# A change to a kernel

A Trainium2 kernel in raw Bass. Each change is traced through the code before it is run; then its result is given, and at the end why.

## The inputs

From the reference program:

~~~python
kernel_name = 'mk_decoder_preln_d2_seqx_r4_6285e4'
~~~

The reference program's inputs, by name, type and shape:

~~~text
x: float32 [2, 512, 256]
ctx_512: float32 [2, 1024, 128]
L0_attn_Wq: float32 [256, 1024]
L0_attn_Wk: float32 [256, 1024]
L0_attn_Wv: float32 [256, 1024]
L0_attn_Wo: float32 [1024, 256]
L0_attn_bo: float32 [256]
L0_attn_P: float32 [64, 64]
L0_xattn_Wk: float32 [256, 256]
L0_xattn_bk: float32 [256]
L0_xattn_Wq: float32 [256, 256]
L0_xattn_bq: float32 [256]
L0_xattn_Wv: float32 [256, 256]
L0_xattn_bv: float32 [256]
L0_xattn_Wck: float32 [128, 256]
L0_xattn_bck: float32 [256]
L0_xattn_Wcq: float32 [256, 256]
L0_xattn_bcq: float32 [256]
L0_xattn_Wcv: float32 [128, 256]
L0_xattn_bcv: float32 [256]
L0_xattn_Wp: float32 [256, 256]
L0_xattn_bp: float32 [256]
L0_ffn_Wr: float32 [256, 8]
L0_ffn_br: float32 [8]
L0_ffn_W1: float32 [8, 256, 1024]
L0_ffn_b1: float32 [8, 1024]
L0_ffn_W2: float32 [8, 1024, 256]
L0_ffn_b2: float32 [8, 256]
L1_attn_W_qkv: float32 [768, 256]
L1_attn_W_o: float32 [256, 256]
L1_attn_log_gamma: float32 [16]
L1_xattn_ln1_g: float32 [256]
L1_xattn_ln1_b: float32 [256]
L1_xattn_ln2_g: float32 [256]
L1_xattn_ln2_b: float32 [256]
L1_xattn_a1_wq: float32 [16, 256, 32]
L1_xattn_a1_wk: float32 [16, 256, 32]
L1_xattn_a1_wv: float32 [16, 256, 32]
L1_xattn_a1_li1_w: float32 [512, 256]
L1_xattn_a1_li1_b: float32 [256]
L1_xattn_a1_lnx_g: float32 [256]
L1_xattn_a1_lnx_b: float32 [256]
L1_xattn_a1_lny_g: float32 [256]
L1_xattn_a1_lny_b: float32 [256]
L1_xattn_a1_ln3_g: float32 [256]
L1_xattn_a1_ln3_b: float32 [256]
L1_xattn_a1_li2_w: float32 [256, 1024]
L1_xattn_a1_li2_b: float32 [1024]
L1_xattn_a1_li3_w: float32 [1024, 256]
L1_xattn_a1_li3_b: float32 [256]
L1_xattn_a2_wq: float32 [16, 256, 32]
L1_xattn_a2_wk: float32 [16, 128, 32]
L1_xattn_a2_wv: float32 [16, 128, 32]
L1_xattn_a2_li1_w: float32 [512, 256]
L1_xattn_a2_li1_b: float32 [256]
L1_xattn_a2_lnx_g: float32 [256]
L1_xattn_a2_lnx_b: float32 [256]
L1_xattn_a2_lny_g: float32 [128]
L1_xattn_a2_lny_b: float32 [128]
L1_xattn_a2_ln3_g: float32 [256]
L1_xattn_a2_ln3_b: float32 [256]
L1_xattn_a2_li2_w: float32 [256, 1024]
L1_xattn_a2_li2_b: float32 [1024]
L1_xattn_a2_li3_w: float32 [1024, 256]
L1_xattn_a2_li3_b: float32 [256]
L1_ffn_w_router: float32 [256, 4]
L1_ffn_w_v: float32 [4, 256, 2048]
L1_ffn_w_proj: float32 [4, 1024, 256]
~~~

## The kernel

This version passes the check below. Parts that the changes do not touch are left out, as marked.

~~~python
from contextlib import ExitStack
import numpy as np
import concourse.bass as bass
from concourse import mybir
F32 = mybir.dt.float32
BF16 = mybir.dt.bfloat16
U32 = mybir.dt.uint32
I32 = mybir.dt.int32
ALU = mybir.AluOpType
ACT = mybir.ActivationFunctionType
AX = mybir.AxisListType
P = 128
B, S, D = 2, 512, 256
T = B * S
NC = T // P
SC = S // P
FC = D // P
MEM, CW = 1024, 128
TM = B * MEM
MC = TM // P
H = 16
LN_EPS = 1e-5
PH, PM = 64, 64
PAIRS = H * PH // P
DN = PH ** -0.25
KEPS = 1e-4
E0, HID = 8, 1024
CAP = -(-12 * T // (10 * E0))
E1 = 4
HC = HID // P
NEG = -1e30
BANK = 512
LEAD = 0.5
class Lane:
    def __init__(self, name, sem):
        self.name, self.sem, self.count, self.items, self.seen = name, sem, 0, [], {}
    def wait(self, *tickets):
        for t in tickets:
            if t is None:
                continue
            if isinstance(t, list):
                self.wait(*t)
                continue
            sem, value = t
            if self.seen.get(id(sem), 0) < value:
                self.seen[id(sem)] = value
                self.items.append(lambda e, s=sem, v=value: e.wait_ge(s, v))
    def do(self, make, *tickets, tick=True):
        self.wait(*tickets)
        if not tick:
            self.items.append(lambda e: make(e))
            return None
        self.count += 1
        self.items.append(lambda e: make(e).then_inc(self.sem, 1))
        return (self.sem, self.count)
    def last(self):
        return (self.sem, self.count) if self.count else None
class Arrival:
    def __init__(self, sem):
        self.sem, self.count = sem, 0
    def dma(self, lane, out, in_, *tickets):
        lane.wait(*tickets)
        self.count += 16
        lane.items.append(lambda e: e.dma_start(out, in_).then_inc(self.sem, 16))
        return (self.sem, self.count)
class Slot:
    def __init__(self, at):
        self.at, self.free = at, []
class Ring:
    def __init__(self, slots):
        self.slots, self.n = [Slot(s) for s in slots], 0
    def next(self):
        s = self.slots[self.n % len(self.slots)]
        self.n += 1
        return s
class Program:
    def __init__(self, nc, ctx, a, out, stages):
        self.nc, self.ctx, self.a, self.out = nc, ctx, a, out
        self.nsem = 0
        self.pe, self.act, self.dve, self.pool, self.sp = (
            Lane(n, self.sem("s_" + n)) for n in ("pe", "act", "dve", "pool", "sp"))
        self.lanes = [self.pe, self.act, self.dve, self.pool]
        self.arrivals = []
        self.ps = ctx.enter_context(nc.psum_tensor("psum", [P, 8, BANK], F32))
        self.banks = Ring(range(8))
        self.stages = stages
        self.build()
    def sem(self, name):
        self.nsem += 1
        return self.ctx.enter_context(self.nc.semaphore(name))
    def arrival(self, name):
        s = Arrival(self.sem("d_" + name))
        self.arrivals.append(s)
        return s
    def sb(self, name, shape, dt=F32, ctx=None):
        return (ctx or self.ctx).enter_context(self.nc.sbuf_tensor(name, shape, dt))
    def fence(self, *tickets):
        last = [l.last() for l in self.lanes]
        for l in self.lanes + [self.sp]:
            l.wait(*last, *tickets)
    def chain(self, out, terms, *tickets, tick=True):
        self.pe.wait(*tickets)
        for i, (l, r) in enumerate(terms):
            end = i == len(terms) - 1
            t = self.pe.do(lambda e, l=l, r=r, i=i, end=end: e.matmul(out, l, r, start=i == 0, stop=end),
                           tick=tick and end)
        return t
    def V(self, make, *tickets):
        return self.dve.do(make, *tickets)
    def A(self, make, *tickets):
        return self.act.do(make, *tickets)
    def G(self, make, *tickets):
        return self.pool.do(make, self.pool.last(), *tickets)
    def copy(self, lane, out, in_, *tickets):
        if lane is self.act:
            return lane.do(lambda e: e.activation(out, in_, ACT.Copy), *tickets)
        return lane.do(lambda e: e.tensor_copy(out, in_), *tickets)
    def constants(self):
# ... lines 119 to 148 left out
        done = []
# ... lines 150 to 169 left out
    def feature_copy(self, dst):
        def emit(f, n, view, t):
            lane = self.act if (f + n) % 2 == 0 else self.dve
            return self.copy(lane, dst[:, f, n * BANK:(n + 1) * BANK], view, t)
        return emit
# ... lines 175 to 199 left out
    def norm_x(self):
        done = self.normalize(self.x, self.xn, NC, D, self.x_ready, f"x{self.nsem}")
        t = self.to_features(self.xn, D, NC, done, self.feature_copy(self.xnT))
        self.xn_ready = done
        self.xnT_ready = t
    def performer(self):
        a, ps = self.a, self.ps
        with ExitStack() as mem:
# ... lines 208 to 217 left out
            gm = sb("gm", [P, 4])
            headT = Ring([sb(f"hT{i}", [P, T]) for i in range(2)])
            sq = Ring([sb(f"sq{i}", [P, T]) for i in range(2)])
            qp = Ring([sb(f"qp{i}", [P, NC, P]) for i in range(3)])
            qpT = Ring([sb(f"qpT{i}", [P, T]) for i in range(2)])
            vv = Ring([sb(f"v{i}", [P, NC, 2, PH + 1]) for i in range(2)])
            rden = Ring([sb(f"rd{i}", [P, 2, 2]) for i in range(4)])
            qmx = Ring([sb(f"qmx{i}", [P, NC, 2]) for i in range(2)])
            bd = Ring([sb(f"bd{i}", [P, 2, PH + 1]) for i in range(4)])
            loads = {}
            for n, tile, src in (("k", wk, "L0_attn_Wk"), ("q", wq, "L0_attn_Wq"), ("v", wv, "L0_attn_Wv")):
# ... lines 229 to 236 left out
            for j in range(2):
                t_h = self.G(lambda e, j=j: e.memset(half[64 * j:64 * j + 64, j:j + 1], 0.5 * DN * DN), t_h)
            for s in bd.slots:
                s.free = [self.G(lambda e, s=s: e.memset(s.at[:, :, :], 0.0))]
            for s in vv.slots:
                s.free = [self.G(lambda e, s=s: e.memset(s.at[:, :, :, PH:PH + 1], 1.0))]
            bank = self.banks.next()
# ... lines 244 to 251 left out
            def head_projection(w, pair, t_w):
                hT, s2 = headT.next(), sq.next()
                t_hT, t_sq = [], []
                for n in range(T // BANK):
# ... lines 256 to 258 left out
                    cols = slice(n * BANK, (n + 1) * BANK)
                    t1 = self.A(lambda e, b=bank.at, cols=cols: e.activation(hT.at[:, cols], ps[:, b, :], ACT.Copy), t, hT.free)
                    t2 = self.A(lambda e, b=bank.at, cols=cols: e.activation(s2.at[:, cols], ps[:, b, :], ACT.Square), t, s2.free)
                    bank.free = [t2]
# ... lines 263 to 286 left out
            t_kd, t_kp, queries, values, outputs = [], {}, {}, {}, {}
            def keys(projection):
                pair = projection[0]
                res, t_d = head_features(projection, 1)
                for n, (bank, t) in enumerate(res):
                    t1 = self.V(lambda e, b=bank.at, i=2 * pair + n: e.tensor_reduce(kmax[:, i:i + 1], ps[:, b, :], AX.X, ALU.max), t)
                    t2 = self.A(lambda e, b=bank.at, n=n: e.activation(
                        kdd[:, pair, 4 * n:4 * n + 4, :], ps[:, b, :].rearrange("p (c m) -> p c m", c=4), ACT.Copy), t, t1)
                    bank.free = [t2]
                t_kd.append([t2, t_d])
                return t1
            def key_exp(pair):
                kv = heads_of(kdd[:, pair, :, :])
                kb = diag[:, 1, pair, :, :].rearrange("p c h -> p (c h)")
                t = self.V(lambda e: e.tensor_scalar(kb, kb, gm[:, 2:3], None, ALU.add), t_gm, t_kd[pair])
                t = self.V(lambda e: e.scalar_tensor_tensor(
                    kv, kv, DN, kb.unsqueeze(2).broadcast_to([P, 2 * NC, PM]), ALU.mult, ALU.subtract), t)
                t = self.A(lambda e: e.activation(kdd[:, pair, :, :], kdd[:, pair, :, :], ACT.Exp), t)
                t_kp[pair] = self.G(lambda e: e.tensor_scalar(kdd[:, pair, :, :], kdd[:, pair, :, :], KEPS, None, ALU.add), t)
# ... lines 306 to 325 left out
            def value_projection(pair):
                v = vv.next()
                t_v = []
                for n in range(2):
# ... lines 330 to 335 left out
                    t = self.A(lambda e, n=n, b=bank.at: e.activation(
                        v.at[:, 4 * n:4 * n + 4, :, 0:PH], ps[:, b, :].rearrange("p (c h m) -> p c h m", c=4, h=2), ACT.Copy), t, v.free)
                    bank.free = [t]
                    t_v.append(t)
                values[pair] = v, t_v
            def contexts(pair):
                v, t_v = values[pair]
                bank = self.banks.next()
                W = 2 * (PH + 1)
                for b in range(B):
                    t = self.chain(ps[:, bank.at, b * W:(b + 1) * W],
                                   [(kdd[:, pair, c, :], v.at[:, c, :, :].rearrange("p h m -> p (h m)")) for c in range(SC * b, SC * b + SC)],
                                   bank.free, t_kp[pair], t_v, tick=b == B - 1)
                v.free = [t]
# ... lines 350 to 359 left out
            def turn_queries(pair):
                q, t_qp = queries[pair]
                qT = qpT.next()
                t_qT = self.to_features(q.at, P, NC, [t_qp] * NC, lambda f, n, view, t: self.copy(
                    self.act if n else self.dve, qT.at[:, n * BANK:(n + 1) * BANK], view, t, qT.free))
                q.free = list(t_qT)
                return qT, t_qT
            def output(pair, blks, t_b, qT, t_qT):
                y = queries[pair][0]
                ready = []
                for n in range(NC // 2):
                    bank = self.banks.next()
                    view = ps[:, bank.at, 0:4 * (PH + 1)].rearrange("p (c h m) -> p c h m", c=2, h=2)
                    blk = blks[2 * n // SC]
                    for k in range(2):
                        c = 2 * n + k
# ... lines 376 to 389 left out
            def turn_output(pair):
                y, ready = outputs[pair]
                yT = kdd[:, pair, :, :].rearrange("p c m -> p (c m)")
                t = self.to_features(y.at, P, NC, ready, lambda f, n, view, t: self.copy(
                    self.act if n else self.dve, yT[:, n * BANK:(n + 1) * BANK], view, t))
                y.free = list(t)
                t_y.extend(t)
            ahead = head_projection(wk, 0, loads["k"])
            for pair in range(PAIRS):
                now = ahead
                ahead = head_projection(wk, pair + 1, loads["k"]) if pair + 1 < PAIRS else head_projection(wq, 0, loads["q"])
                t_mx = keys(now)
            value_projection(0)
            t = self.V(lambda e: e.tensor_reduce(gm[:, 0:1], kmax[:, :], AX.X, ALU.max), t_mx)
# ... lines 404 to 441 left out
        at, views = 0, {}
# ... lines 443 to 451 left out
        bank.free = [t]
# ... lines 453 to 455 left out
    def scratch(self, name, feats, tokens):
        return self.nc.dram_tensor("scratch_" + name, (3, feats, tokens), BF16).ap()
    def parts_out(self, mem, tag):
        self.sent = 0
        return Ring([(self.sb(f"{tag}_t{i}", [P, BANK], F32, mem), self.sb(f"{tag}_p{i}", [P, 3, BANK], BF16, mem),
                      self.arrival(f"{tag}_w{i}")) for i in range(4)])
    def send_parts(self, ring, view, bias, t, dram, f, n):
        slot = ring.next()
        rest, parts, arr = slot.at
        if bias is None:
            t = self.A(lambda e: e.activation(parts[:, 0, :], view, ACT.Copy), t, slot.free)
            t_read = self.V(lambda e: e.tensor_tensor(rest[:, :], view, parts[:, 0, :], ALU.subtract), t)
        else:
            t = self.A(lambda e: e.activation(parts[:, 0, :], view, ACT.Identity, bias=bias), t, slot.free)
            t_read = self.V(lambda e: e.scalar_tensor_tensor(rest[:, :], view, bias, parts[:, 0, :], ALU.add, ALU.subtract), t)
        t = self.A(lambda e: e.activation(parts[:, 1, :], rest[:, :], ACT.Copy), t_read)
        lane = self.G if self.sent % 2 else self.V
        self.sent += 1
        t = lane(lambda e: e.tensor_tensor(parts[:, 2, :], rest[:, :], parts[:, 1, :], ALU.subtract), t)
        t = arr.dma(self.sp, dram[:, f * P:(f + 1) * P, n * BANK:(n + 1) * BANK].rearrange("s p t -> p s t"), parts[:, :, :], t)
        slot.free = [t]
        return t, t_read
    def project_parts(self, ring, w, fs, rhs, t_w, t_in, bias, dram, tokens, feats):
        done = {}
        for n in range(tokens // BANK):
            for m in range(feats // P):
                bank = self.banks.next()
                t = self.chain(self.ps[:, bank.at, :], [(w[:, f, m * P:(m + 1) * P], rhs(f, n)) for f in range(fs)],
                               bank.free, t_w, t_in)
                done[m, n], t_read = self.send_parts(ring, self.ps[:, bank.at, :], None if bias is None else bias[:, m:m + 1], t, dram, m, n)
                bank.free = [t_read]
        return done
    def attend(self, tag, jobs, d, scale, mem, kmax, softmax=True, nbuf=3):
        ps, pe = self.ps, self.pe
        spec = self.PARTS16 if d == 16 else self.PARTS32
        sets = []
        for i in range(nbuf):
            qs = [self.sb(f"{tag}_qs{i}{u}", [P, 4, S], BF16, mem) for u in range(len(spec))]
            ks = [self.sb(f"{tag}_ks{i}{u}", [P, 4, kmax], BF16, mem) for u in range(len(spec))]
            nm = self.sb(f"{tag}_nm{i}", [P, 4, 4], F32, mem)
            nt = self.sb(f"{tag}_nt{i}", [P, 4, 4], F32, mem)
            np_ = self.sb(f"{tag}_np{i}", [P, 4, 4, 3], BF16, mem)
            nmT = self.sb(f"{tag}_nmT{i}", [12, S], BF16, mem)
            st = dict(qs=qs, ks=ks, nm=nm, nt=nt, np=np_, nmT=nmT, arr=self.arrival(f"{tag}_l{i}"), arm=self.arrival(f"{tag}_m{i}"),
                      free=[], t_one=None)
            if softmax:
                for u, (pairs, row) in enumerate(spec):
                    if row is not None:
                        st["t_one"] = self.G(lambda e, k=ks[u], row=row: e.memset(k[row:row + 3, :, :], 1.0))
            sets.append(st)
        def settle(job, t_end):
            r = raws.next()
            t_raw = self.A(lambda e: e.activation(r.at[:, :], ps[:, 6, :], ACT.Copy), t_end, r.free)
            acc.free = [t_raw]
            if not softmax:
                r.free = [job["done"](job, r.at, t_raw, None, None)]
                return
            dn, t_dn = r, t_raw
            if d == 32:
                dn = dens.next()
                t_dn = self.A(lambda e: e.activation(dn.at[:, :], ps[:, 7, :], ACT.Copy), t_end, dn.free)
                acc.free = [t_dn]
            yield
            pr = pairs_ring.next()
            for i in range(SC):
                t = self.chain(ps[:, pr.at, 4 * i:4 * i + 4], [(dn.at[:, i * P:(i + 1) * P], pick[:, :])], t_dn, t_pick, pr.free, tick=i == SC - 1)
            rc = rec.next()
            small, wide = rc.at
            t_rc = self.V(lambda e: e.reciprocal(small[:, :], ps[:, pr.at, 0:4 * SC]), t, rc.free)
            pr.free = [t_rc]
            t_rc = self.V(lambda e: e.tensor_copy(wide[:, :, :], small[:, :].unsqueeze(2).broadcast_to([P, 4 * SC, 32])), t_rc)
            if dn is not r:
                dn.free = [t]
            yield
            pb = pairs_ring.next()
            for i in range(SC):
                t = self.chain(ps[:, pb.at, i * P:(i + 1) * P],
                               [(wide[:, 4 * i:4 * i + 4, :].rearrange("p h r -> p (h r)"), self.ident[:, :])], t_rc, pb.free, tick=i == SC - 1)
            rc.free = [t]
            t = job["done"](job, r.at, t_raw, ps[:, pb.at, :], t)
            pb.free, r.free = [t], [t]
        def load(n):
            job, st = jobs[n], sets[n % nbuf]
            arr = st["arr"]
            self.sp.wait(st["free"], job["ready"])
            for u, (pairs, row) in enumerate(spec):
                for i, (qp, kp) in enumerate(pairs):
                    for (dram, first), part, tile, width in ((job["q"], qp, st["qs"][u], S), (job["k"], kp, st["ks"][u], job["keys"])):
                        src = dram[part, job["rows"]:job["rows"] + 4 * d, first:first + width].rearrange("(h i) t -> i h t", h=4)
                        t = arr.dma(self.sp, tile[i * d:(i + 1) * d, :, 0:width], src)
            st["loaded"] = t
        def pass1(n):
            job, st = jobs[n], sets[n % nbuf]
            pairs = spec[0][0]
            K = len(pairs) * d
            q, k = st["qs"][0], st["ks"][0]
            t_r = None
            for i in range(SC):
                if job["mode"] == "causal":
                    for jj in range(2):
                        pr = pairs_ring.next()
                        N = (i + 1) * P
                        for j in range(2):
                            h = 2 * jj + j
                            pe.do(lambda e, h=h, b=pr.at + j, i=i, N=N: e.matmul(
                                ps[:, b, 0:N], q[0:K, h, i * P:(i + 1) * P], k[0:K, h, 0:N], start=True, stop=False),
                                pr.free, st["loaded"], tick=False)
                            t = pe.do(lambda e, b=pr.at + j, i=i, N=N: e.matmul(
                                ps[:, b, N - P:N], self.identb[:, :], self.mask_qk[:, :], start=False, stop=True),
                                self.t_const, tick=j == 1)
                        t_r = self.V(lambda e, b=pr.at, i=i, jj=jj, N=N: e.tensor_reduce(
                            st["nm"][:, i, 2 * jj:2 * jj + 2], ps[:, b:b + 2, 0:N], AX.X, ALU.max, negate=True), t, st.get("nm_free"))
                        pr.free = [t_r]
                        yield
                elif job["keys"] == S:
                    for jj in range(2):
                        pr = pairs_ring.next()
                        for j in range(2):
                            t = pe.do(lambda e, h=2 * jj + j, b=pr.at + j, i=i: e.matmul(
                                ps[:, b, :], q[0:K, h, i * P:(i + 1) * P], k[0:K, h, 0:S], start=True, stop=True),
                                pr.free, st["loaded"], tick=j == 1)
                        t_r = self.V(lambda e, b=pr.at, i=i, jj=jj: e.tensor_reduce(
                            st["nm"][:, i, 2 * jj:2 * jj + 2], ps[:, b:b + 2, :], AX.X, ALU.max, negate=True), t, st.get("nm_free"))
                        pr.free = [t_r]
                        yield
                else:
                    for h in range(4):
                        pr = pairs_ring.next()
                        for j in range(2):
                            t = pe.do(lambda e, h=h, j=j, b=pr.at + j, i=i: e.matmul(
                                ps[:, b, :], q[0:K, h, i * P:(i + 1) * P], k[0:K, h, j * S:(j + 1) * S], start=True, stop=True),
                                pr.free, st["loaded"], tick=j == 1)
                        t_r = self.V(lambda e, b=pr.at, i=i, h=h: e.tensor_reduce(
                            st["nm"][:, i, h:h + 1], ps[:, b:b + 2, :], AX.XY, ALU.max, negate=True), t, st.get("nm_free"))
                        pr.free = [t_r]
                        yield
            nm, nt, np_, nmT = st["nm"], st["nt"], st["np"], st["nmT"]
            t = self.V(lambda e: e.tensor_copy(np_[:, :, :, 0], nm[:, :, :]), t_r, st.get("np_free"))
            t = self.V(lambda e: e.tensor_tensor(nt[:, :, :], nm[:, :, :], np_[:, :, :, 0], ALU.subtract), t)
            t = self.V(lambda e: e.tensor_copy(np_[:, :, :, 1], nt[:, :, :]), t)
            t = self.V(lambda e: e.tensor_tensor(np_[:, :, :, 2], nt[:, :, :], np_[:, :, :, 1], ALU.subtract), t)
            st["nm_free"] = t
            pr = pairs_ring.next()
            view = ps[0:12, pr.at, 0:S // 2].bitcast(BF16)
            for i in range(SC):
                t2 = pe.do(lambda e, i=i: e.transpose(view[:, i * P:(i + 1) * P], np_[:, i, :, :].rearrange("p h s -> p (h s)"),
                                                     self.identb[:, :]), t, pr.free, self.t_const, tick=i == SC - 1)
            st["np_free"] = t2
            t = self.V(lambda e: e.tensor_copy(nmT[:, :], view), t2, st.get("nmT_free"))
            pr.free = [t]
            u = len(spec) - 1
            row = spec[u][1]
            for h in range(4):
                t3 = st["arm"].dma(self.sp, st["qs"][u][row:row + 3, h, :], nmT[3 * h:3 * h + 3, :], t)
            st["maxed"] = st["nmT_free"] = t3
            yield
        def pass2(n):
            job, st = jobs[n], sets[n % nbuf]
            chunks = job["keys"] // P
            order = list(range(chunks))[::-1] if job["mode"] == "upper" else list(range(chunks))
            late = []
            first = [True]
            def values(c, jj, w, wd, t, t_wd, last):
                start = c == order[0]
                lo, hi = (c * P, S) if job["mode"] == "causal" else (0, c * P) if job["mode"] == "upper" else (0, S)
                heads = [(j, 2 * jj + j) for j in range(2)]
                if hi > lo:
                    for j, h in heads:
                        t1 = pe.do(lambda e, j=j, h=h: e.matmul(
                            ps[32 * h:32 * h + 32, 6, lo:hi], job["v"](c, h), w.at[:, j, lo:hi], start=start,
                            stop=last and wd is None), t, acc.free, job["v_ready"], tick=j == 1)
                if softmax and d == 32:
                    for j, h in heads:
                        o = 32 * ((h + 2) % 4)
                        t1 = pe.do(lambda e, j=j, o=o: e.matmul(
                            ps[o:o + 32, 7, :], self.ones[:, 0:32], w.at[:, j, :], start=start, stop=last), t, acc.free, tick=j == 1)
                w.free = [t1]
                if wd is not None:
                    for j, h in heads:
                        t1 = pe.do(lambda e, j=j, h=h: e.matmul(
                            ps[32 * h:32 * h + 32, 6, c * P:(c + 1) * P], job["v"](c, h), wd.at[:, j, :], start=False, stop=last),
                            t_wd, job["v_ready"], tick=j == 1)
                    wd.free = [t1]
                return t1
            for c in order:
                lo = c * P if job["mode"] == "causal" else 0
                for jj in range(2):
                    pr = pairs_ring.next()
                    for j in range(2):
                        h = 2 * jj + j
                        out = ps[:, pr.at + j, lo:S]
                        pe.wait(pr.free, st["loaded"], st["maxed"] if softmax else None, st["t_one"])
                        for u, (pairs, row) in enumerate(spec):
                            K = len(pairs) * d + (3 if softmax and row is not None else 0)
                            end = u == len(spec) - 1 and job["mode"] != "causal" or (u == len(spec) - 1 and not softmax)
                            t = pe.do(lambda e, u=u, K=K, h=h, c=c, out=out, lo=lo, end=end: e.matmul(
                                out, st["ks"][u][0:K, h, c * P:(c + 1) * P], st["qs"][u][0:K, h, lo:S], start=u == 0, stop=end),
                                tick=end and j == 1)
                        if job["mode"] == "causal" and softmax:
                            t = pe.do(lambda e, b=pr.at + j, lo=lo: e.matmul(
                                ps[:, b, lo:lo + P], self.identb[:, :], self.mask_kq[:, :], start=False, stop=True), tick=j == 1)
                    w = wts.next()
                    if softmax:
                        t = self.A(lambda e, w=w, b=pr.at, lo=lo: e.activation(w.at[:, :, lo:S], ps[:, b:b + 2, lo:S], ACT.Exp, scale=scale),
                                   t, w.free)
                    else:
                        t = self.V(lambda e, w=w, b=pr.at, lo=lo, jj=jj: e.tensor_tensor(
                            w.at[:, :, lo:S], ps[:, b:b + 2, lo:S], job["decay"](jj, S - lo), ALU.mult), t, w.free, job["decay_ready"])
                    pr.free = [t]
                    wd, t_wd = None, None
                    if job["mode"] == "upper":
                        wd = wds.next()
                        t_wd = self.G(lambda e, wd=wd, w=w, c=c: e.affine_select(
                            out=wd.at[:, :, :], in_=w.at[:, :, c * P:(c + 1) * P], compare_op=ALU.is_gt, fill=0.0, base=0,
                            pattern=[[0, 2], [-1, P]], channel_multiplier=1), t, wd.free)
                    late.append((c, jj, w, wd, t, t_wd, c == order[-1]))
                    if len(late) > (1 if d == 32 else 2):
                        for _ in range(1 if d == 32 else 2):
                            values(*late.pop(0))
                    yield
            while late:
                t_end = values(*late.pop(0))
            st["free"] = [t_end]
            job["end"] = t_end
        yield
        for n in range(min(nbuf - 1, len(jobs))):
            load(n)
        yield
        pairs_ring = Ring([0, 2, 4])
        for i, s in enumerate(pairs_ring.slots):
            s.free = self.banks.slots[2 * i].free + self.banks.slots[2 * i + 1].free
        acc = Slot(6)
        acc.free = self.banks.slots[6].free + self.banks.slots[7].free
        items = lambda m: (2 * SC if jobs[m]["keys"] == S else 4 * SC) + 1
        maxima, given = {}, {}
        def give(m, share):
            if not softmax or m >= len(jobs):
                return
            if m not in maxima:
                maxima[m], given[m] = pass1(m), 0
            while given[m] < items(m) and given[m] < items(m) * share:
                next(maxima[m], None)
                given[m] += 1
        give(0, 1)
        if nbuf > 2:
            give(1, LEAD)
        yield
        wts = Ring([self.sb(f"{tag}_w{i}", [P, 2, S], F32, mem) for i in range(4 if d == 32 else 5)])
        if jobs[0]["mode"] == "upper":
            wds = Ring([self.sb(f"{tag}_wd{i}", [P, 2, P], F32, mem) for i in range(3)])
        raws = Ring([self.sb(f"{tag}_raw{i}", [P, S], F32, mem) for i in range(2)])
        if softmax:
            off, turn = (16, 0) if d == 16 else (0, 2)
            pick = self.sb(f"{tag}_pick", [P, 4], F32, mem)
            t = self.G(lambda e: e.memset(pick[:, :], 0.0))
            t_pick = self.G(lambda e: e.affine_select(out=pick[:, 0:4 - turn], in_=pick[:, 0:4 - turn], compare_op=ALU.not_equal, fill=1.0,
                                                      base=-off - 32 * turn, pattern=[[-32, 4 - turn]], channel_multiplier=1), t)
            if turn:
                t_pick = self.G(lambda e: e.affine_select(out=pick[:, turn:4], in_=pick[:, turn:4], compare_op=ALU.not_equal, fill=1.0,
                                                          base=-off, pattern=[[-32, turn]], channel_multiplier=1), t_pick)
            rec = Ring([(self.sb(f"{tag}_rec{i}", [P, SC * 4], F32, mem), self.sb(f"{tag}_rex{i}", [P, SC * 4, 32], F32, mem)) for i in range(2)])
            dens = raws if d == 16 else Ring([self.sb(f"{tag}_den{i}", [P, S], F32, mem) for i in range(2)])
        settling = iter(())
        for n, job in enumerate(jobs):
            if n + nbuf - 1 < len(jobs):
                load(n + nbuf - 1)
            steps = 2 * job["keys"] // P
            for k, _ in enumerate(pass2(n)):
                if k >= 1:
                    next(settling, None)
                now = (k + 1) / steps
                if nbuf > 2:
                    give(n + 1, now + LEAD)
                    give(n + 2, now - (1 - LEAD))
                else:
                    give(n + 1, (k + 1 - 3) / (0.72 * steps - 3))
            for _ in settling:
                pass
            give(n + 1, 1)
            settling = settle(job, job["end"])
            next(settling, None)
        for _ in settling:
            pass
        for i, s in enumerate(pairs_ring.slots):
            self.banks.slots[2 * i].free = list(s.free)
            self.banks.slots[2 * i + 1].free = list(s.free)
        for i in (6, 7):
            self.banks.slots[i].free = list(acc.free)
    def context(self):
        with ExitStack() as mem:
            ctx = self.sb("ctx", [P, MC, CW], F32, mem)
            src = self.a["ctx_512"].rearrange("b (c p) d -> p (b c) d", p=P)
            t_c = self.arrival("ctx").dma(self.sp, ctx[:, :, :], src)
            self.ctxT_ready = self.to_features(ctx, CW, MC, [t_c] * MC, lambda f, n, view, t: self.copy(
                self.act if n % 2 else self.dve, self.ctxT[:, n * BANK:(n + 1) * BANK], view, t))
            self.fence()
    def cross_attention(self):
        a, ps = self.a, self.ps
        self.context()
        with ExitStack() as mem:
            sb = lambda n, s, dt=F32: self.sb("xa_" + n, s, dt, mem)
            W = {}
            tW = {}
            for n, rows in (("Wq", FC), ("Wk", FC), ("Wcq", FC), ("Wck", 1), ("Wv", FC), ("Wcv", 1)):
                W[n] = sb(n, [P, rows, D])
                tW[n] = self.arrival("xa" + n).dma(self.sp, W[n][:, :, :], a["L0_xattn_" + n].rearrange("(f p) n -> p f n", p=P))
            bcol, t_bc = self.columns(mem, "xab", ["L0_xattn_" + n for n in ("bq", "bk", "bcq", "bck")])
            brow = sb("brow", [P, 3, D])
            abr = self.arrival("xabr")
            for i, n in enumerate(("bv", "bcv", "bp")):
                t_br = abr.dma(self.sp, brow[:, i, :], a["L0_xattn_" + n].partition_broadcast(P))
            dh = D // H
            wp = sb("wp", [P, 4, D])
            t_wz = self.G(lambda e: e.memset(wp[:, :, :], 0.0))
            awp = self.arrival("xawp")
            for h in range(4):
                t_wp = awp.dma(self.sp, wp[32 * h:32 * h + dh, :, :], a["L0_xattn_Wp"].rearrange("(g h i) n -> h i g n", g=4, h=4)[h], t_wz)
            v = sb("v", [P, NC, H, 32])
# ... lines 774 to 777 left out
            dq, dk, dcq, dck = (self.scratch("xa" + n, D, w) for n, w in (("q", T), ("k", T), ("cq", T), ("ck", TM)))
            jobs = []
            attention = self.attend("xa", jobs, dh, dh ** -0.5, mem, MEM)
            next(attention)
            with ExitStack() as tmp:
# ... lines 783 to 789 left out
                t_y = []
                def done(job, raw, t_raw, rden, t_rden):
                    b, g = job["b"], job["g"]
                    y = yT[:, g, b * S:(b + 1) * S]
                    if not job["cross"]:
                        t_self[b, g] = self.V(lambda e: e.tensor_tensor(y, raw[:, :], rden, ALU.mult), t_rden)
                        return t_self[b, g]
                    q = yc.next()
                    t2 = self.V(lambda e: e.tensor_tensor(q.at[:, :], raw[:, :], rden, ALU.mult), t_rden, q.free)
                    t3 = self.G(lambda e: e.tensor_tensor(y, y, q.at[:, :], ALU.add), t2, t_self[b, g])
                    q.free = [t3]
                    t_y.append(t3)
                    return t2
                def jobs_of(cross):
                    out = []
                    for b in range(B):
                        for g in range(4):
# ... lines 807 to 809 left out
                            out.append(dict(q=((dcq if cross else dq), b * S), k=((dck, b * MEM) if cross else (dk, b * S)), rows=rows,
                                            keys=MEM if cross else S, mode="full" if cross else "causal", b=b, g=g, cross=cross,
                                            v=(lambda c, h, b=b, g=g: vc[:, b * MC // B + c, 4 * g + h, :]) if cross else
                                              (lambda c, h, b=b, g=g: v[:, b * SC + c, 4 * g + h, :]),
                                            v_ready=t_vc if cross else t_v,
                                            ready=[(r_cq if cross else r_q)[m, b]] + [(r_ck if cross else r_k)[m, n] for n in kn],
# ... lines 816 to 818 left out
                r_ck = self.project_parts(ring, W["Wck"], 1, cT, tW["Wck"], self.ctxT_ready, bcol["L0_xattn_bck"], dck, TM, D)
                jobs += jobs_of(False) + jobs_of(True)
                next(attention)
                for c in range(NC):
# ... lines 823 to 842 left out
                next(attention)
                self.fence(*[s.free for s in ring.slots])
            yT = sb("yT", [P, 4, T])
            yc = Ring([sb(f"yc{i}", [P, S]) for i in range(2)])
            for _ in attention:
                pass
# ... lines 849 to 857 left out
        ps = self.ps
# ... lines 859 to 874 left out
        bank.free = [t]
# ... lines 876 to 888 left out
    def moe(self):
        a, ps = self.a, self.ps
        SLOTS = E0 * CAP
        NR = -(-SLOTS // P)
        with ExitStack() as mem:
# ... lines 894 to 901 left out
            t_b2 = self.arrival("mob2").dma(self.sp, b2[:, :], a["L0_ffn_b2"].rearrange("e d -> (e d)").unsqueeze(0))
            wring = Ring([(sb(f"w1_{i}", [P, FC, HID]), sb(f"w2_{i}", [P, HC, D]), self.arrival(f"mow{i}")) for i in range(4)])
            zero = sb("zero", [P, D])
            t_zero = self.G(lambda e: e.memset(zero[:, :], 0.0))
            xg = self.nc.dram_tensor("scratch_xg", (SLOTS + 2 * T, D), F32).ap()
            yo = self.nc.dram_tensor("scratch_yo", (SLOTS + 1, D), F32).ap()
# ... lines 908 to 912 left out
            def load(e):
                slot = wring.next()
                w1, w2, arr = slot.at
                arr.dma(self.sp, w1[:, :, :], a["L0_ffn_W1"][e].rearrange("(f p) n -> p f n", p=P), slot.free)
                t = arr.dma(self.sp, w2[:, :, :], a["L0_ffn_W2"][e].rearrange("(f p) n -> p f n", p=P))
                weights[e] = (slot, w1, w2, t)
# ... lines 919 to 926 left out
            before = sb("before", [P, P])
# ... lines 928 to 931 left out
            G = sb("G", [P, NC, E0])
# ... lines 933 to 941 left out
            K = 7
# ... lines 943 to 973 left out
            W = 2 * E0
# ... lines 975 to 1007 left out
            for c in range(NC):
                for k in range(2):
                    sc.count += 16
                    self.pool.items.append(lambda e, c=c, k=k: e.indirect_dma_start(
                        xg, bass.IndirectOffsetOnAxis(ap=to[:, k, c:c + 1], axis=0), self.xn[:, c, :], None).then_inc(sc.sem, 16))
            t_sc = (sc.sem, sc.count)
# ... lines 1014 to 1022 left out
            for f in range(FC):
                for r0 in range(0, NR, 4):
                    bank = self.banks.next()
                    rs = list(range(r0, min(NR, r0 + 4)))
                    for r in rs:
                        m = P if r < full else rest
# ... lines 1029 to 1034 left out
                    t_g.append(t1)
            hT = Ring([sb(f"hT{i}", [P, HC, CAP]) for i in range(2)])
            os_ = Ring([(sb(f"o{i}", [P, 2, D]), self.arrival(f"moo{i}")) for i in range(2)])
            t_done = []
            for x in range(E0):
# ... lines 1040 to 1055 left out
                ot, oarr = o.at
                for r, (lo, n) in enumerate(((0, P), (P, CAP - P))):
                    bank = self.banks.next()
                    t = self.chain(ps[0:n, bank.at, 0:D], [(h.at[:, m, lo:lo + n], w2[:, m, :]) for m in range(HC)] +
                                   [(self.ones[0:1, 0:n], b2[0:1, x * D:(x + 1) * D])], bank.free, t_h, t_b2, self.t_ones)
                    t1 = self.V(lambda e, n=n, r=r, b=bank.at, ot=ot: e.tensor_copy(ot[0:n, r, :], ps[0:n, b, 0:D]), t, o.free)
                    bank.free = [t1]
                    t2 = oarr.dma(self.sp, yo[x * CAP + lo:x * CAP + lo + n, :], ot[0:n, r, :], t1)
                    if r == 0:
                        first = t2
# ... lines 1066 to 1070 left out
            ga = [self.arrival(f"moga{i}") for i in range(8)]
            gb = Ring([(sb(f"g{i}", [P, D]), ga[i]) for i in range(8)])
            self.pool.wait(t_done, t_fro)
            self.x_ready = []
            for c in range(NC):
                for k in range(2):
# ... lines 1077 to 1079 left out
                    arr.count += 16
                    self.pool.items.append(lambda e, c=c, k=k, gt=gt, arr=arr: e.indirect_dma_start(
                        gt[:, :], None, yo, bass.IndirectOffsetOnAxis(ap=fro[:, k, c:c + 1], axis=0)).then_inc(arr.sem, 16))
                    t = self.V(lambda e, c=c, k=k, gt=gt: e.scalar_tensor_tensor(
                        self.x[:, c, :], gt[:, :], top[:, c, k:k + 1], self.x[:, c, :], ALU.mult, ALU.add),
                        (arr.sem, arr.count), self.dve.last())
                    g.free = [t]
                self.x_ready.append(t)
            self.fence()
    def retention(self):
        a, ps = self.a, self.ps
        dk = D // H
        with ExitStack() as mem:
# ... lines 1093 to 1095 left out
            v = sb("v", [P, NC, H, 32])
            jobs = []
            attention = self.attend("re", jobs, dk, 1.0, mem, S, softmax=False)
            next(attention)
            decay = sb("decay", [P, H, S])
# ... lines 1101 to 1110 left out
            with ExitStack() as tmp:
# ... lines 1112 to 1149 left out
                for c in range(NC):
                    bank = self.banks.next()
                    t = self.chain(ps[:, bank.at, :], [(self.xnT[:, f, c * P:(c + 1) * P], wT[:, f, D:3 * D]) for f in range(FC)],
                                   bank.free, t_wT, self.xnT_ready)
                    t1 = self.A(lambda e, c=c, b=bank.at: e.activation(kt[:, c, :], ps[:, b, 0:D], ACT.Copy), t)
                    t2 = self.A(lambda e, c=c, b=bank.at: e.activation(
                        v[:, c, :, 0:dk], ps[:, b, D:2 * D].rearrange("p (h i) -> p h i", h=H), ACT.Copy), t, t_v0)
                    bank.free = [t2]
                    t_k.append(t1)
# ... lines 1159 to 1174 left out
                def send(f, n, view, t):
                    r_k[f, n], t_read = self.send_parts(ring, view, None, t, dkk, f, n)
                    return t_read
                self.to_features(kt, D, NC, [t_kn] * NC, send)
                t_y = []
                def done(job, raw, t_raw, rden, t_rden):
                    b, g = job["b"], job["g"]
                    t_y.append(self.G(lambda e: e.tensor_copy(yT[:, g, b * S:(b + 1) * S], raw[:, :]), t_raw))
                    return t_y[-1]
                for b in range(B):
                    for g in range(4):
                        rows = g * 4 * dk
                        jobs.append(dict(q=(dq, b * S), k=(dkk, b * S), rows=rows, keys=S, mode="causal", b=b, g=g,
                                         v=lambda c, h, b=b, g=g: v[:, b * SC + c, 4 * g + h, :], v_ready=t_v[-1],
                                         decay=lambda jj, n, g=g: decay[:, 4 * g + 2 * jj:4 * g + 2 * jj + 2, 0:n], decay_ready=t_dec,
                                         ready=[r_q[rows // P, b], r_k[rows // P, b]], done=done))
                next(attention)
                next(attention)
                self.fence(*[s.free for s in ring.slots])
            yT = sb("yT", [P, 4, T])
            for _ in attention:
# ... lines 1196 to 1204 left out
    def mha(self, pre, xb, xb_ready, cross):
        a, ps = self.a, self.ps
        A = "L1_xattn_" + pre + "_"
        dh = 32
        HD = H * dh
# ... lines 1210 to 1213 left out
        with ExitStack() as mem:
# ... lines 1215 to 1222 left out
            core = sb("core", [P, NC, D])
            y = sb("y", [P, NC, D])
            def affine(g, b, dst):
                def emit(f, n, view, t):
                    return self.A(lambda e: e.activation(dst[:, f, n * BANK:(n + 1) * BANK], view, ACT.Identity,
                                                         bias=vecs[A + b][:, f:f + 1], scale=vecs[A + g][:, f:f + 1]), t, t_c)
                return emit
            with ExitStack() as att:
                ab = lambda n, s, dt=F32: self.sb(pre + n, s, dt, att)
                v = ab("v", [P, ny, HD])
                jobs = []
                attention = self.attend(pre, jobs, dh, dh ** -0.5, att, ty // B, nbuf=2 if cross else 3)
                next(attention)
                dq, dk = self.scratch(pre + "q", HD, T), self.scratch(pre + "k", HD, ty)
                with ExitStack() as tmp:
# ... lines 1238 to 1248 left out
                        def both(f, n, view, t):
                            affine("lnx_g", "lnx_b", self.xnT)(f, n, view, t)
                            return affine("lny_g", "lny_b", yT)(f, n, view, t)
# ... lines 1252 to 1267 left out
                    t_o = []
                    def settled(job, raw, t_raw, rden, t_rden):
                        b, g = job["b"], job["g"]
                        t_o.append(self.V(lambda e: e.tensor_tensor(oT[:, g, b * S:(b + 1) * S], raw[:, :], rden, ALU.mult), t_rden))
                        return t_o[-1]
                    for b in range(B):
                        for g in range(4):
                            kn = [2 * b, 2 * b + 1] if cross else [b]
                            jobs.append(dict(q=(dq, b * S), k=(dk, b * (ty // B)), rows=g * P, keys=ty // B, mode="full" if cross else "upper",
                                             b=b, g=g, v=lambda c, h, b=b, g=g: v[:, b * (ny // B) + c, (4 * g + h) * dh:(4 * g + h + 1) * dh],
                                             v_ready=t_v, ready=[r_q[g, b]] + [r_k[g, n] for n in kn], done=settled))
# ... lines 1279 to 1328 left out
    def scale_shift(self, tile, g, b, ready, t_gb):
        out = []
        for c in range(NC):
            t = self.G(lambda e, c=c: e.tensor_tensor(tile[:, c, :], tile[:, c, :], g, ALU.mult), ready[c], t_gb)
            out.append(self.G(lambda e, c=c: e.tensor_tensor(tile[:, c, :], tile[:, c, :], b, ALU.add), t))
        return out
# ... lines 1335 to 1352 left out
    def swiglu(self):
        a, ps = self.a, self.ps
        NT = NC + E1 - 1
        with ExitStack() as mem:
# ... lines 1357 to 1361 left out
            xg = self.nc.dram_tensor("scratch_swx", (NT * P, D), F32).ap()
            yo = self.nc.dram_tensor("scratch_swy", (NT * P, D), F32).ap()
# ... lines 1364 to 1378 left out
            before = sb("before", [P, P])
# ... lines 1380 to 1443 left out
            def turn(i):
                bank = self.banks.next()
                for f in range(FC):
                    t = self.pe.do(lambda e, f=f, i=i, b=bank.at: e.transpose(
                        ps[:, b, f * P:(f + 1) * P], xs[:, i, f * P:(f + 1) * P], self.ident[:, :]), t_xs[i], bank.free, tick=f == FC - 1)
                t_T[i] = self.copy(self.act, xgT[:, i, :], ps[:, bank.at, 0:D], t)
                bank.free = [t_T[i]]
# ... lines 1451 to 1524 left out
STAGE_FUNCTIONS = {0: Program.performer, 1: Program.cross_attention, 2: Program.moe, 3: Program.retention,
# ... lines 1526 to 1531 left out
        def _(e):
            for f in p.sp.items:
                f(e)
        @block.tensor
        def _(e):
            for f in p.pe.items:
                f(e)
        @block.scalar
        def _(e):
            for f in p.act.items:
                f(e)
        @block.vector
        def _(e):
            for f in p.dve.items:
                f(e)
        @block.gpsimd
        def _(e):
            for f in p.pool.items:
                f(e)
    return p
NAMES = ["x", "ctx_512"] + ["L0_attn_" + n for n in ("Wq", "Wk", "Wv", "Wo", "bo", "P")] \
# ... lines 1553 to 1560 left out
STAGES = (0, 1, 2, 3, 4, 5)
def kernel(**inputs):
# ... lines 1563 to 1566 left out
    for name in NAMES:
        v = np.ascontiguousarray(inputs[name])
        arrays["in_" + name] = v
        aps.append(nc.dram_tensor("in_" + name, v.shape, mybir.dt.from_np(v.dtype), kind="ExternalInput").ap())
    out = nc.dram_tensor("out_0", (B, S, D), F32, kind="ExternalOutput").ap()
# ... lines 1572 to 1575 left out
~~~

## The check

Each version is built for the chip and then run in the instruction-level simulator with its race detector on. The run must end, and the outputs must be finite and agree with the reference within bounds. A version can fail by a data race, a semaphore race, a deadlock, NaN or inf, wrong values, a read of memory that it has not written, or a refusal by the build. The simulator fills memory that was never written with NaN and refuses most reads of bytes that still belong to an earlier tile.

## Change 1, to the kernel above

~~~diff
--- before.py
+++ after.py
@@ -505,7 +505,8 @@
             sets.append(st)
         def settle(job, t_end):
             r = raws.next()
-            t_raw = self.A(lambda e: e.activation(r.at[:, :], ps[:, 6, :], ACT.Copy), t_end, r.free)
+            acc = job["acc"]
+            t_raw = self.A(lambda e: e.activation(r.at[:, :], ps[:, acc.at, :], ACT.Copy), t_end, r.free)
             acc.free = [t_raw]
             if not softmax:
                 r.free = [job["done"](job, r.at, t_raw, None, None)]
@@ -513,8 +514,8 @@
             dn, t_dn = r, t_raw
             if d == 32:
                 dn = dens.next()
-                t_dn = self.A(lambda e: e.activation(dn.at[:, :], ps[:, 7, :], ACT.Copy), t_end, dn.free)
-                acc.free = [t_dn]
+                t_dn = self.V(lambda e: e.tensor_copy(dn.at[:, :], ps[:, 7, :]), t_end, dn.free)
+                acc.free = [t_raw, t_dn]
             yield
             pr = pairs_ring.next()
             for i in range(SC):
@@ -532,7 +533,7 @@
                 t = self.chain(ps[:, pb.at, i * P:(i + 1) * P],
                                [(wide[:, 4 * i:4 * i + 4, :].rearrange("p h r -> p (h r)"), self.ident[:, :])], t_rc, pb.free, tick=i == SC - 1)
             rc.free = [t]
-            t = job["done"](job, r.at, t_raw, ps[:, pb.at, :], t)
+            t = job["done"](job, r.at, t_raw, ps[:, pb.at, :], [t, t_raw])
             pb.free, r.free = [t], [t]
         def load(n):
             job, st = jobs[n], sets[n % nbuf]
@@ -595,6 +596,7 @@
             t = self.V(lambda e: e.tensor_copy(np_[:, :, :, 1], nt[:, :, :]), t)
             t = self.V(lambda e: e.tensor_tensor(np_[:, :, :, 2], nt[:, :, :], np_[:, :, :, 1], ALU.subtract), t)
             st["nm_free"] = t
+            yield
             pr = pairs_ring.next()
             view = ps[0:12, pr.at, 0:S // 2].bitcast(BF16)
             for i in range(SC):
@@ -611,6 +613,7 @@
             yield
         def pass2(n):
             job, st = jobs[n], sets[n % nbuf]
+            acc = job["acc"] = accs.next()
             chunks = job["keys"] // P
             order = list(range(chunks))[::-1] if job["mode"] == "upper" else list(range(chunks))
             late = []
@@ -622,7 +625,7 @@
                 if hi > lo:
                     for j, h in heads:
                         t1 = pe.do(lambda e, j=j, h=h: e.matmul(
-                            ps[32 * h:32 * h + 32, 6, lo:hi], job["v"](c, h), w.at[:, j, lo:hi], start=start,
+                            ps[32 * h:32 * h + 32, acc.at, lo:hi], job["v"](c, h), w.at[:, j, lo:hi], start=start,
                             stop=last and wd is None), t, acc.free, job["v_ready"], tick=j == 1)
                 if softmax and d == 32:
                     for j, h in heads:
@@ -633,7 +636,7 @@
                 if wd is not None:
                     for j, h in heads:
                         t1 = pe.do(lambda e, j=j, h=h: e.matmul(
-                            ps[32 * h:32 * h + 32, 6, c * P:(c + 1) * P], job["v"](c, h), wd.at[:, j, :], start=False, stop=last),
+                            ps[32 * h:32 * h + 32, acc.at, c * P:(c + 1) * P], job["v"](c, h), wd.at[:, j, :], start=False, stop=last),
                             t_wd, job["v_ready"], tick=j == 1)
                     wd.free = [t1]
                 return t1
@@ -684,9 +687,10 @@
         pairs_ring = Ring([0, 2, 4])
         for i, s in enumerate(pairs_ring.slots):
             s.free = self.banks.slots[2 * i].free + self.banks.slots[2 * i + 1].free
-        acc = Slot(6)
-        acc.free = self.banks.slots[6].free + self.banks.slots[7].free
-        items = lambda m: (2 * SC if jobs[m]["keys"] == S else 4 * SC) + 1
+        accs = Ring([6, 7] if d == 16 else [6])
+        for s in accs.slots:
+            s.free = self.banks.slots[6].free + self.banks.slots[7].free
+        items = lambda m: (2 * SC if jobs[m]["keys"] == S else 4 * SC) + 2
         maxima, given = {}, {}
         def give(m, share):
             if not softmax or m >= len(jobs):
@@ -740,7 +744,7 @@
             self.banks.slots[2 * i].free = list(s.free)
             self.banks.slots[2 * i + 1].free = list(s.free)
         for i in (6, 7):
-            self.banks.slots[i].free = list(acc.free)
+            self.banks.slots[i].free = [t for s in accs.slots for t in s.free]
     def context(self):
         with ExitStack() as mem:
             ctx = self.sb("ctx", [P, MC, CW], F32, mem)
~~~

### Trace

1. Hunks in order.
 - `settle`: takes `acc = job["acc"]`; the raw copy reads `ps[:, acc.at, :]`.
 - `settle`, d == 32: the bank 7 denominator copy moves from ACT to DVE; `acc.free = [t_raw, t_dn]`.
 - `settle`: `done` gets `[t, t_raw]` as its last argument.
 - `pass1`: one extra `yield` between the split of the maxima and the transposes.
 - `pass2`: `acc = job["acc"] = accs.next()`; both value matmuls write `acc.at`.
 - Set-up: `accs = Ring([6, 7] if d == 16 else [6])`, each slot seeded with the frees of banks 6 and 7; `items` grows from +1 to +2.
 - Tail: banks 6 and 7 receive all tickets of `accs`.

2. Is `job["acc"]` set before `settle` reads it, and does it name the right bank? `pass2(n)` is a generator whose body starts at the first trip of `enumerate(pass2(n))`, and it stores the slot in that job's own dict. `settling = settle(job, job["end"])` follows the exhausted loop, and `next(settling, None)` runs it up to its first `yield`. Trips for d = 16: job 0 takes slot 0 (bank 6), job 1 slot 1 (bank 7), job 2 bank 6, and the last of 16 jobs (n = 15) bank 7. Each `settle` binds `acc` as its own local, and the deferred lambda reads `acc.at` from that local, which is never rebound. In `pass2` the nested `values` closes over that generator's `acc`. Job 1's generator is a separate frame, so job 0's lambdas still give bank 6 when they run. The binding is sound.

3. Does PE reuse a bank before its reader is done? At job 2, `values` waits on `acc.free` of slot 0. The list was replaced by `acc.free = [t_raw]` in `settle(job 0)`, which was emitted before `pass2(1)` began. So job 2's first write to bank 6 waits for ACT's read of job 0. Job 1 writes bank 7 while ACT reads bank 6: different banks, so the collision rule for bank × quadrant in the Trainium skill (PSUM) does not bite. Within one job all reads of the bank wait on `t_end`, the last ticketed PE instruction, and the tensor engine page states that matmuls complete in program order. Closed.

4. Does bank 7 have another user when d == 16? The denominator matmul into `ps[o:o + 32, 7, :]` is under `if softmax and d == 32`. The score pairs use `Ring([0, 2, 4])`, so banks 0 to 5. With d == 16, `dn, t_dn = r, t_raw`, so nothing reads bank 7 as a denominator. Retention has softmax False and d = 16, and returns before that code. First use of bank 7 waits on `self.banks.slots[6].free + self.banks.slots[7].free`, which covers the projections emitted before. In the printed cross-attention and retention, the projections precede the third `next(attention)`, where the seeding happens, and a `self.fence(...)` follows. The bank is otherwise unclaimed.

5. Accumulation flags in bank 7: the first chunk has `start=True` on heads h = 0..3, each in its own quadrant 32h. For causal, `order[0]` is 0, giving lo:hi = 0:512, so the whole row is written; chunk 3 then adds into 384:512. For full, every chunk covers 0:512. A start clears only its quadrant's bits in its own bank, and the four heads occupy four quadrants. All 128 partitions are written before `raw` reads them. Mode `upper` is set only in `mha`, where `dh = 32`, hence the single bank 6, unchanged. No stale value remains.

6. The DVE denominator copy: `self.V(... tensor_copy(dn.at[:, :], ps[:, 7, :]), t_end, dn.free)`. An fp32 PSUM read into SBUF is legal for VectorE. It runs beside ACT's read of bank 6, a different bank. Next job's matmuls: both the bank 6 and bank 7 matmuls pass `acc.free`, now `[t_raw, t_dn]`, from two lanes. The old single ticket sufficed only because both copies were on ACT; the new list names both. The very first value matmul already waits for the list, and `wait` walks lists. WAR on `dn`: `dn.free = [t]` is the PE pick chain's ticket, and `dens` has two slots, so job n + 2's copy waits on job n's chain. Pick matmuls wait `t_dn`, the DVE ticket. Ordered.

7. Who orders the reader of `raw` for d == 32 now? Before, `t_dn` came after `t_raw` on ACT, so the chain implied it. Now, of the two copies, PE's chain depends only on DVE's. `done` receives `[t, t_raw]`; `settled` waits `t_rden` before its DVE multiply of `raw`, and cross-attention's `done` does so in both branches. `Lane.wait` has `isinstance(t, list)`, so the list is legal in every position used. `r.free = [t]` then holds the consumer's ticket. For d == 16 `raw` is also read by PE's pick chain; the consumer follows through `t_rc` and the broadcast chain. Retention passes `t_raw` itself to Pool. Closed by `[t, t_raw]`.

8. Does the extra `yield` break the count? Causal, or keys = 512: SC = 4 gives 8 reduction yields, the 9th `next` runs the four DVE splits, and the 10th runs the transposes, `nmT` and the arm DMAs. `items` = 8 + 2 = 10. For keys = 1024: 16 + 2 = 18. `give(n + 1, 1)` loops until `given` equals `items`, so `st["maxed"]` is set before `pass2(n + 1)`; job 0 is done by `give(0, 1)`. A middle trip: `give(1, LEAD)` emits 5 of 10. A share above 1 is capped by `given[m] < items(m)`. The count agrees.

9. Does work interleaved at the new yield upset state? Locals `t`, `nm`, `np_`, `nmT` live in the generator frame. `pr = pairs_ring.next()` comes after the yield and its `pr.free` is set before the next yield, so no other code takes the slot with an outdated free list. `st["nm_free"]` is set before the yield, but the same set is used next by job n + nbuf, whose `pass1` cannot start before this one ends: with nbuf = 3, `give(n + 2, ...)` touches at most jobs n + 1 and n + 2. The transposes wait on `t`, the last DVE split, so all three parts of `np_` are written. Nothing is open here.

10. Deadlock: every ticket passed is a Python value made by an earlier emission, and each lane runs its items in emission order. The DVE denominator copy waits on `t_end`, whose PE instructions were emitted before it and wait only on still earlier items. No cycle can form. Semaphores stay one per lane with monotonic counts, and the change adds no DMA increments.

11. Tail: `self.banks.slots[i].free = [t for s in accs.slots for t in s.free]` gives banks 6 and 7 both last reads (d == 16) or `t_raw` and `t_dn` (d == 32). No name `acc` remains in the outer body of `attend`. The lines of `mha` between its `next(attention)` calls are left out, and nothing is claimed about them; the DVE write into `dn` there uses a buffer that ACT wrote before, and `fence` as printed makes every lane wait on the four compute lanes.

12. Weighing: no fault was found. The riskiest new access is DVE's read of bank 7 split from ACT's read of bank 6, closed by `acc.free = [t_raw, t_dn]` for the next writer and by `[t, t_raw]` for the reader of `raw`. The forecast is a pass.

Verdict before the run: it passes the check (chance of passing: 93 in 100).

### Result

The version passed the check.

## Why change 1 passed

A near version failed with a data race:

~~~text
RaceCondition: Single-core race (core 0)
READ(a1_raw1) without proper synchronization with prior op WRITE(a1_raw1) which is Activation instruction #648, but this READ is only synchronized with Activation instructions through #647.
Prior Instruction I-11699 : ACT Activation wait:S[s_dve]>=1216 out=[dt.float32@a1_raw1_set:[[512, 128], [1, 512]]] in=[dt.float32@psum_set+3072:[[4096, 128], [1, 512]], 0, 1, 0] func=ActivationFunctionType.Copy  update:S[s_act]++1
[cut]
~~~

From that version to this one:

~~~diff
--- before.py
+++ after.py
@@ -534,5 +534,5 @@
                                [(wide[:, 4 * i:4 * i + 4, :].rearrange("p h r -> p (h r)"), self.ident[:, :])], t_rc, pb.free, tick=i == SC - 1)
             rc.free = [t]
-            t = job["done"](job, r.at, t_raw, ps[:, pb.at, :], t)
+            t = job["done"](job, r.at, t_raw, ps[:, pb.at, :], [t, t_raw])
             pb.free, r.free = [t], [t]
         def load(n):
@@ -597,4 +597,5 @@
             t = self.V(lambda e: e.tensor_tensor(np_[:, :, :, 2], nt[:, :, :], np_[:, :, :, 1], ALU.subtract), t)
             st["nm_free"] = t
+            yield
             pr = pairs_ring.next()
             view = ps[0:12, pr.at, 0:S // 2].bitcast(BF16)
@@ -690,5 +691,5 @@
         for s in accs.slots:
             s.free = self.banks.slots[6].free + self.banks.slots[7].free
-        items = lambda m: (2 * SC if jobs[m]["keys"] == S else 4 * SC) + 1
+        items = lambda m: (2 * SC if jobs[m]["keys"] == S else 4 * SC) + 2
         maxima, given = {}, {}
         def give(m, share):
~~~

The change could most easily have broken at the read of `raw` when `d == 32`. Formerly both copies ran on ACT, the bank 7 copy after the raw copy, so the pick chain's wait on `t_dn` implied `t_raw`. Now `t_dn = self.V(...)` runs on DVE, and the pick chain's wait on `t_dn`, behind the ticket `t` handed to `done`, no longer covers ACT's write of `r.at`. The line that keeps it right is `t = job["done"](job, r.at, t_raw, ps[:, pb.at, :], [t, t_raw])`; `settled` waits on it as `t_rden`.

The near version passed only `t`. Its message names the prior write: ACT #648, `a1_raw1`, read from `psum_set+3072`, which is 6 × 512, so bank 6: the raw copy. The reader was synchronized with ACT only through #647, one short. The reader is not printed; it is likely the DVE multiply of `raw` in `settled`. With `d == 16` the pick chain waits on `t_raw` itself, so that path stayed ordered.

The rule, from the code and the message: an order between two lanes exists only through a waited ticket. The next writer of the banks is covered by `acc.free = [t_raw, t_dn]`.

The trace in hindsight. Step 7 decided it: it saw that, of the two copies, PE's chain "depends only on DVE" and closed the read with `[t, t_raw]`, the same line the near version lacks. Recounted: 8 + 2 = 10 and 16 + 2 = 18 items match the yields; job 15 takes bank 7; `give(1, LEAD)` emits 5 of 10. The pass settles, for the checker, the alternation of banks 6 and 7 and the extra yield. Step 4 rests on printed calls in partly left-out functions, and step 11 leaves the omitted lines of `mha` open. Chip behaviour of either version: not run.

To carry over. When one of two copies moves to another engine, check each later reader that was ordered only because both copies shared one queue, and find the ticket that now names the copy left behind.
